# A change to a kernel

A Trainium2 kernel in raw Bass. Each change is traced through the code before it is run; then its result is given, and at the end why.

## The inputs

The reference program's inputs, by name, type and shape:

~~~text
x: float32 [64, 256, 256]
ctx_1024: float32 [64, 77, 256]
mask_BxSxS2_ik0: int32 [64, 256, 77]
g_xattn: float32 [1]
g_ffn: float32 [1]
L0_xattn_W: float32 [256, 256]
L0_xattn_b: float32 [256]
L0_ffn_weight: float32 [256, 256]
~~~

## The kernel

This version passes the check below.

~~~python
from contextlib import ExitStack
import concourse.bass as bass
from concourse import mybir
F32 = mybir.dt.float32
F32R = mybir.dt.float32r
I32 = mybir.dt.int32
ALU = mybir.AluOpType
ACT = mybir.ActivationFunctionType
AX = mybir.AxisListType
P = 128
B = 32
N = 8
R = 4
AHEAD = 5
EPS = 1e-5
ROOT = 16.0
NEG = -1e9
DMA = 16
def flamingo_block(nc: bass.Bass, x: bass.AP, ctx: bass.AP, mask: bass.AP, g_xattn: bass.AP,
                   g_ffn: bass.AP, w_q: bass.AP, b_q: bass.AP, w_ffn: bass.AP, out: bass.AP):
    NB, S, D = x.shape
    K = ctx.shape[1]
    T = S // P
    C = D // P
    assert ROOT * ROOT == D and T == 2 and C == 2 and K <= P and NB % N == 0 and 2 * C * K <= 512 and T * D <= 512
    x_rows = x.rearrange("b (p j) d -> b p j d", j=T)
    out_rows = out.rearrange("b (p j) d -> b p j d", j=T)
    mask_pairs = mask.rearrange("b (p j) k -> p b j k", j=T)
    ctx_keys = ctx.rearrange("b k d -> k b d")
    G = P // B
    H = -(-2 * K // B)
    ctx_cols = ctx.rearrange("b k (i e) -> i (b k) e", i=G)
    wq_rows = w_q.rearrange("(p c) i -> p c i", c=C)
    with ExitStack() as stack:
        def sb(name, shape, dt=F32):
            return stack.enter_context(nc.sbuf_tensor(name, shape, dt))
        def ps(name, shape):
            return stack.enter_context(nc.psum_tensor(name, shape, F32))
        def sem(name):
            return stack.enter_context(nc.semaphore(name))
        ident = sb("ident", [P, P])
        ident_r = sb("ident_r", [P, P], F32R)
        wq_raw = sb("wq_raw", [P, C, D])
        wq_c = sb("wq_c", [P, C, D])
        wf_raw = sb("wf_raw", [P, C, D])
        wf_neg = sb("wf_neg", [P, C, D])
        wf_sign = sb("wf_sign", [P, C, D])
        wf_c = sb("wf_c", [P, C, D])
        wf_t = sb("wf_t", [P, C, D], F32R)
        row_sum = sb("row_sum", [P, 2 * C])
        row_mean = sb("row_mean", [P, 2 * C])
        bq_col = sb("bq_col", [P, C])
        g_raw = sb("g_raw", [P, 2])
        g_tanh = sb("g_tanh", [P, 2])
        gate_ffn = sb("gate_ffn", [P, T])
        minus_half = sb("minus_half", [P, 2, T])
        eps = sb("eps", [P, 2, T])
        one = sb("one", [P, 1])
        first_exp = sb("first_exp", [P, 1])
        wq_copy = sb("wq_copy", [P, D])
        x_in = sb("x_in", [P, N, T, D])
        mask_in = sb("mask_in", [P, N, T, K], I32)
        ctx_v = sb("ctx_v", [K, N, D])
        ctx_sq = sb("ctx_sq", [P, 2, H, B, C])
        ctx_t = sb("ctx_t", [P, 2, C, H * B])
        m_sb = sb("m_sb", [P, C, R, K])
        xs = sb("xs", [P, R, T, D])
        xs_r = sb("xs_r", [P, 2, T, D], F32R)
        x_t = sb("x_t", [P, 2, C, S])
        neg_mask = sb("neg_mask", [P, 2, T, K])
        neg_l = sb("neg_l", [P, 2, T, K])
        neg_max = sb("neg_max", [P, R, T])
        prob = sb("prob", [P, 2, T, K])
        prob_sum = sb("prob_sum", [P, R, T])
        recip = sb("recip", [P, R, T])
        p_t = sb("p_t", [K, 2, S])
        x1 = sb("x1", [P, R, T, D])
        x1_hi = sb("x1_hi", [P, 2, C, S], F32R)
        x1_lo = sb("x1_lo", [P, 2, C, S], F32R)
        st = sb("st", [P, R, 2, T, 3])
        ve = sb("ve", [P, R, 2, T])
        rstd = sb("rstd", [P, R, 2, T])
        bias1 = sb("bias1", [P, R, T])
        c2 = sb("c2", [P, R, T])
        ffn_scaled = sb("ffn_scaled", [P, 2, D])
        y = sb("y", [P, R, T, D])
        xt_ps = ps("xt_ps", [P, C, S])
        ctx_ps = ps("ctx_ps", [P, 512])
        l_ps = ps("l_ps", [P, 512])
        pt_ps = ps("pt_ps", [P, 512])
        pv_ps = ps("pv_ps", [P, T, D])
        x1t_ps = ps("x1t_ps", [P, C, S])
        ffn_ps = [ps(f"ffn_ps{j}", [P, 512]) for j in range(T)]
        wq_loaded = sem("wq_loaded")
        bq_loaded = sem("bq_loaded")
        gates_loaded = sem("gates_loaded")
        wf_loaded = sem("wf_loaded")
        ident_ready = sem("ident_ready")
        half_ready = sem("half_ready")
        ident_r_ready = sem("ident_r_ready")
        gate_ready = sem("gate_ready")
        tanh_ready = sem("tanh_ready")
        prep_step = sem("prep_step")
        wq_mean_done = sem("wq_mean_done")
        wq_sum_done = sem("wq_sum_done")
        wq_ready = sem("wq_ready")
        wf_ready = sem("wf_ready")
        wft_psum = sem("wft_psum")
        wft_ready = sem("wft_ready")
        x_loaded = [sem(f"x_loaded{r}") for r in range(N)]
        mask_loaded = [sem(f"mask_loaded{h}") for h in range(N // 2)]
        ctx_loaded = [sem(f"ctx_loaded{h}") for h in range(N // 2)]
        y_stored = [sem(f"y_stored{r}") for r in range(R)]
        stats1_done = sem("stats1_done")
        ve_done = sem("ve_done")
        rstd_done = sem("rstd_done")
        bias1_done = sem("bias1_done")
        xs0_done = sem("xs0_done")
        xs1_done = sem("xs1_done")
        xs_moved = [sem(f"xs_moved{i}") for i in range(2)]
        negmask_done = sem("negmask_done")
        xt_psum = sem("xt_psum")
        xt_done = sem("xt_done")
        xt_half_done = sem("xt_half_done")
        l_psum = sem("l_psum")
        logits_done = sem("logits_done")
        exp_done = sem("exp_done")
        pt_psum = sem("pt_psum")
        pt_done = sem("pt_done")
        recip_done = sem("recip_done")
        pv_psum = sem("pv_psum")
        x1_done = sem("x1_done")
        stats2_done = sem("stats2_done")
        c2_done = sem("c2_done")
        x1t_psum = sem("x1t_psum")
        hi_done = sem("hi_done")
        lo_done = sem("lo_done")
        ffn_psum = sem("ffn_psum")
        ffn_scaled_done = sem("ffn_scaled_done")
        y_done = sem("y_done")
        y_last_done = sem("y_last_done")
        sq_loaded = [sem(f"sq_loaded{h}") for h in range(2)]
        keys_psum = sem("keys_psum")
        keys_done = sem("keys_done")
        m_psum = sem("m_psum")
        m_done = sem("m_done")
        def at_least(eng, s, value):
            if not isinstance(value, int) or value > 0:
                eng.wait_ge(s, value)
        def landed(t0, n, ring=N):
            return t0 * (DMA // ring) + DMA * (n // ring + 1)
        def squares(t0, n):
            return not isinstance(t0, int) or 6 <= t0 + n < NB - 2
        def sq_landed(t0, n):
            return t0 * (G * DMA // 4) + G * DMA * (n // 4 - (n % 4 == 0))
        def norm1_at(n):
            return (n - 3) % R
        def norm2_at(n):
            return (n + 2) % R
        def moves(t0, n):
            return not isinstance(t0, int) or MOVE_FIRST <= t0 + n < MOVE_END
        def moved(t0, n):
            return t0 * (DMA // 2) + DMA * ((n - MOVE_FIRST) // 2 + 1)
        def exists(t0, n):
            return not isinstance(t0, int) or 0 <= t0 + n < NB
        FIRST = N
        LAST = NB - N
        END = NB + 3
        MOVE_FIRST = 6
        MOVE_END = NB - 4
        def pipeline(eng, slot, begin=0):
            for t in range(begin, FIRST):
                slot(t - t % N, t % N)
            with eng.Fori(FIRST // N, LAST // N) as group:
                for r in range(N):
                    slot(group * N, r)
            for t in range(LAST, END):
                slot(t - t % N, t % N)
        block = stack.enter_context(nc.Block())
        @block.sync
        def _(sp):
            def load_x(t0, n):
                sp.dma_start(x_in[:, n % N], x_rows[t0 + n]).then_inc(x_loaded[n % N], DMA)
            def load_mask(t0, n):
                i = n % N
                sp.dma_start(mask_in[:, i:i + 2],
                             mask_pairs[:, bass.ds(t0 + n, 2)]).then_inc(mask_loaded[i // 2], DMA)
            def load_ctx(t0, n):
                i = n % N
                sp.dma_start(ctx_v[:, i:i + 2],
                             ctx_keys[:, bass.ds(t0 + n, 2)]).then_inc(ctx_loaded[i // 2], DMA)
            def load_squares(t0, n):
                h = n // 2 % 2
                for i in range(G):
                    keys = ctx_cols[i][bass.ds((t0 + n) * K, H * B)].rearrange("(h s) e -> s h e", s=B)
                    sp.dma_start(ctx_sq[i * B:(i + 1) * B, h].rearrange("p h r c -> p h (r c)"),
                                 keys).then_inc(sq_loaded[h], DMA)
            def move_xs(t0, n):
                i = n % 2
                sp.wait_ge(xs0_done, t0 + n + 1)
                sp.wait_ge(xs1_done, t0 + n + 1)
                sp.dma_start(xs_r[:, i].bitcast(F32), xs[:, n % R]).then_inc(xs_moved[i], DMA)
            load_x(0, 0)
            load_ctx(0, 0)
            load_x(0, 1)
            load_x(0, 2)
            load_mask(0, 0)
            load_ctx(0, 2)
            load_x(0, 3)
            sp.dma_start(wf_raw[:], w_ffn.rearrange("(c p) i -> p c i", c=C)).then_inc(wf_loaded, DMA)
            load_x(0, 4)
            load_mask(0, 2)
            def slot(t0, r):
                t = t0 + r
                if moves(t0, r + 2):
                    move_xs(t0, r + 2)
                if exists(t0, r + AHEAD):
                    at_least(sp, x1_done, t - 2)
                    load_x(t0, r + AHEAD)
                if r % 2 == 0 and exists(t0, r + 4):
                    at_least(sp, pv_psum, t - 2)
                    at_least(sp, negmask_done, t - 2)
                    load_ctx(t0, r + 4)
                    load_mask(t0, r + 4)
                    if squares(t0, r + 4):
                        at_least(sp, keys_done, t + 2)
                        load_squares(t0, r + 4)
                if exists(t0, r - 3):
                    i = (r - 3) % R
                    sp.wait_ge(y_done, t - 2)
                    sp.wait_ge(y_last_done, t - 2)
                    sp.dma_start(out_rows[t - 3], y[:, i]).then_inc(y_stored[i], DMA)
            pipeline(sp, slot)
            for i in range(R):
                sp.wait_ge(y_stored[i], DMA * (NB // R))
        @block.gpsimd
        def _(pool):
            pool.memset(ident[:], 0.0).then_inc(ident_ready, 1)
            pool.memset(one[:], 1.0 / ROOT).then_inc(half_ready, 1)
            pool.memset(minus_half[:], -0.5).then_inc(half_ready, 1)
            pool.memset(eps[:], D * EPS).then_inc(half_ready, 1)
            pool.wait_ge(ident_ready, 1)
            pool.affine_select(out=ident[:], in_=ident[:], compare_op=ALU.not_equal, fill=1.0, base=0,
                               pattern=[[-1, P]], channel_multiplier=1).then_inc(ident_ready, 1)
            pool.wait_ge(half_ready, 3)
            def add_eps(i, kinds):
                pool.tensor_tensor(ve[:, i, kinds], st[:, i, kinds, :, 2], eps[:, kinds], ALU.add).then_inc(ve_done, 1)
            def power(i, kinds, k):
                pool.wait_ge(ve_done, k)
                pool.tensor_tensor(rstd[:, i, kinds], ve[:, i, kinds], minus_half[:, kinds],
                                   ALU.pow).then_inc(rstd_done, 1)
            def bias(n):
                i = norm1_at(n)
                for j in range(T):
                    ins = pool.tensor_scalar(bias1[:, n % R, j:j + 1], st[:, i, 0, j:j + 1, 1], -1.0,
                                             rstd[:, i, 0, j:j + 1], ALU.mult, ALU.mult)
                ins.then_inc(bias1_done, 1)
            def negmask(n):
                pool.tensor_scalar(neg_mask[:, n % 2], mask_in[:, n % N], -1.0, NEG, ALU.add,
                                   ALU.mult).then_inc(negmask_done, 1)
            def norm1(n):
                pool.wait_ge(stats1_done, n + 1)
                add_eps(norm1_at(n), slice(0, 1))
                power(norm1_at(n), slice(0, 1), n + 1)
            def norm1_scaled(n):
                norm1(n)
                pool.wait_ge(rstd_done, n + 1)
                bias(n)
            norm1(0)
            norm1(1)
            pool.wait_ge(mask_loaded[0], DMA)
            negmask(0)
            negmask(1)
            norm1_scaled(2)
            norm1_scaled(3)
            pool.wait_ge(mask_loaded[1], DMA)
            pool.wait_ge(logits_done, 1)
            negmask(2)
            norm1_scaled(4)
            def last_sum(t0, n):
                i = n % R
                pool.wait_ge(ffn_scaled_done, t0 + n + 1)
                if exists(t0, n - R):
                    pool.wait_ge(y_stored[i], landed(t0, n - R, R))
                pool.tensor_tensor(y[:, i, T - 1], ffn_scaled[:, n % 2], x1[:, i, T - 1],
                                   ALU.add).then_inc(y_last_done, 1)
            def mask_there(t0, n):
                pool.wait_ge(mask_loaded[n % N // 2], landed(t0, n))
                pool.wait_ge(logits_done, t0 + n - 1)
            def slot(t0, r):
                t = t0 + r
                kinds = slice(0 if exists(t0, r + 3) else 1, 2 if exists(t0, r - 2) else 1)
                late = isinstance(t, int) and t == 2
                if late:
                    mask_there(t0, r + 1)
                    negmask(r + 1)
                    pool.wait_ge(gate_ready, 2)
                if exists(t0, r + 3):
                    pool.wait_ge(stats1_done, t + 4)
                if exists(t0, r - 2):
                    pool.wait_ge(stats2_done, t - 1)
                if kinds.start < kinds.stop:
                    add_eps(r % R, kinds)
                    power(r % R, kinds, t + 4)
                    pool.wait_ge(rstd_done, t + 4)
                if exists(t0, r - 2):
                    pool.tensor_tensor(c2[:, (r - 2) % R], rstd[:, r % R, 1], gate_ffn[:],
                                       ALU.mult).then_inc(c2_done, 1)
                if exists(t0, r + 3):
                    bias(r + 3)
                if exists(t0, r + 1) and not late:
                    mask_there(t0, r + 1)
                if exists(t0, r - 3):
                    last_sum(t0, r - 3)
                if exists(t0, r + 1) and not late:
                    negmask(r + 1)
            pipeline(pool, slot, 2)
        @block.scalar
        def _(act):
            def scale_rows(t0, n):
                act.wait_ge(bias1_done, t0 + n - 1)
                act.wait_ge(x_loaded[n % N], landed(t0, n))
                at_least(act, xt_psum, t0 + n - 3)
                for j, done in enumerate((xs0_done, xs1_done)):
                    act.activation(xs[:, n % R, j], x_in[:, n % N, j], ACT.Identity,
                                   scale=rstd[:, norm1_at(n), 0, j:j + 1],
                                   bias=bias1[:, n % R, j:j + 1]).then_inc(done, 1)
            def keys_step(pair, count):
                act.wait_ge(keys_psum, count)
                act.activation(ctx_t[:, pair, :, 0:2 * K], ctx_ps[:, 0:C * 2 * K].rearrange("p (c k) -> p c k", c=C),
                               ACT.Copy).then_inc(keys_done, 2)
            def m_step(c, pair, count, psum=ctx_ps):
                act.wait_ge(m_psum, count)
                act.activation(m_sb[:, c, 2 * pair:2 * pair + 2],
                               psum[:, 0:2 * K].rearrange("p (b k) -> p b k", b=2),
                               ACT.Copy, scale=-ROOT).then_inc(m_done, 1)
            def transposed_half(n):
                act.wait_ge(xt_psum, n + 1)
                act.activation(x_t[:, n, 0], xt_ps[:, 0], ACT.Identity, bias=one[:]).then_inc(xt_done, 1)
            act.dma_start(wq_raw[:], wq_rows).then_inc(wq_loaded, DMA)
            act.dma_start(bq_col[:], b_q.rearrange("(p c) -> p c", c=C)).then_inc(bq_loaded, DMA)
            act.wait_ge(half_ready, 3)
            act.activation(first_exp[:], one[:], ACT.Exp)
            act.dma_start(g_raw[:, 0:1], g_xattn.partition_broadcast(P)).then_inc(gates_loaded, DMA)
            act.dma_start(g_raw[:, 1:2], g_ffn.partition_broadcast(P)).then_inc(gates_loaded, DMA)
            act.wait_ge(wq_loaded, DMA)
            act.activation(wq_copy[:], wq_raw[:, 1], ACT.Copy,
                           accum_out=row_sum[:, 1:2]).then_inc(wq_sum_done, 1)
            keys_step(0, 1)
            act.wait_ge(wq_mean_done, C)
            act.activation(wq_c[:, 1], wq_raw[:, 1], ACT.Identity, bias=row_mean[:, 1:2]).then_inc(wq_ready, 1)
            m_step(0, 0, 1)
            m_step(1, 0, 2, pt_ps)
            transposed_half(0)
            def exps(t0, n):
                act.wait_ge(logits_done, t0 + n + 1)
                at_least(act, pt_psum, t0 + n - 1)
                for j in range(T):
                    ins = act.activation(prob[:, n % 2, j], neg_l[:, n % 2, j], ACT.Exp, scale=-1.0,
                                         bias=neg_max[:, n % R, j:j + 1],
                                         accum_out=prob_sum[:, n % R, j:j + 1])
                ins.then_inc(exp_done, 1)
            def transposed_p(t0, n):
                act.wait_ge(pt_psum, t0 + n + 1)
                at_least(act, pv_psum, t0 + n - 1)
                act.activation(p_t[:, n % 2], pt_ps[0:K, 0:S], ACT.Copy,
                               scale=g_tanh[0:K, 0:1]).then_inc(pt_done, 1)
            def transposed_x(t0, n):
                act.wait_ge(xt_psum, t0 + n + 1)
                at_least(act, l_psum, t0 + n - 1)
                act.activation(x_t[:, n % 2], xt_ps[:], ACT.Identity, bias=one[:]).then_inc(xt_done, 1)
            def scaled_ffn(t0, n):
                act.wait_ge(c2_done, t0 + n + 1)
                act.wait_ge(ffn_psum, t0 + n + 1)
                at_least(act, y_last_done, t0 + n - 1)
                act.activation(ffn_scaled[:, n % 2], ffn_ps[T - 1][:, 0:D], ACT.Copy,
                               scale=c2[:, n % R, T - 1:T]).then_inc(ffn_scaled_done, 1)
            def high(t0, n):
                act.wait_ge(x1t_psum, t0 + n + 1)
                at_least(act, ffn_psum, t0 + n - 1)
                act.activation(x1_hi[:, n % 2], x1t_ps[:], ACT.Copy).then_inc(hi_done, 1)
            transposed_half(1)
            exps(0, 0)
            keys_step(1, 2)
            act.wait_ge(gates_loaded, 2 * DMA)
            act.activation(g_tanh[:], g_raw[:], ACT.Tanh).then_inc(tanh_ready, 1)
            scale_rows(0, 2)
            act.wait_ge(tanh_ready, 1)
            transposed_p(0, 0)
            transposed_x(0, 2)
            exps(0, 1)
            m_step(0, 1, 3)
            m_step(1, 1, 4, ffn_ps[1])
            scale_rows(0, 3)
            def slot(t0, r):
                t = t0 + r
                second = isinstance(t, int) and t == 2
                third = isinstance(t, int) and t == 3
                if exists(t0, r - 1):
                    transposed_p(t0, r - 1)
                if second:
                    high(t0, 0)
                    act.wait_ge(wft_psum, 1)
                    for i in range(C):
                        ins = act.activation(wf_t[:, i], ffn_ps[i][:, 0:D], ACT.Copy)
                    ins.then_inc(wft_ready, 1)
                if r % 2 == 0 and exists(t0, r + 2) and not squares(t0, r + 2):
                    keys_step((r // 2 + 1) % 2, 3 if t < 4 else 4)
                if second:
                    scale_rows(t0, 4)
                if exists(t0, r + 1):
                    transposed_x(t0, r + 1)
                if third:
                    high(t0, 1)
                if exists(t0, r - 3):
                    scaled_ffn(t0, r - 3)
                if exists(t0, r - 2) and not second and not third:
                    high(t0, r - 2)
                if third:
                    scale_rows(t0, 5)
                if exists(t0, r):
                    exps(t0, r)
                if r % 2 == 0 and exists(t0, r + 2):
                    m_step(0, (r // 2 + 1) % 2, t + 3)
                if r % 2 == 1 and exists(t0, r + 1):
                    m_step(1, (r // 2 + 1) % 2, t + 3)
                if exists(t0, r + 3) and not second:
                    scale_rows(t0, r + 3)
            pipeline(act, slot, 2)
        @block.vector
        def _(dve):
            def moments(src, i, k, kind, done):
                dve.bn_stats(st[:, k, kind].rearrange("p j s -> p (j s)"),
                             src[:, i].rearrange("p j d -> p d j")).then_inc(done, 1)
            def stats1(t0, n):
                dve.wait_ge(x_loaded[n % N], landed(t0, n))
                at_least(dve, bias1_done, t0 + n - 5)
                moments(x_in, n % N, norm1_at(n), 0, stats1_done)
            step = [0]
            def prepared(ins):
                step[0] += 1
                ins.then_inc(prep_step, 1)
                return step[0]
            def scale_rows(n):
                i = norm1_at(n)
                dve.wait_ge(rstd_done, n + 1)
                for j, done in enumerate((xs0_done, xs1_done)):
                    dve.tensor_scalar(xs[:, n, j], x_in[:, n, j], st[:, i, 0, j:j + 1, 1],
                                      rstd[:, i, 0, j:j + 1], ALU.subtract, ALU.mult).then_inc(done, 1)
            def transposed_half(n):
                dve.wait_ge(xt_psum, n + 1)
                dve.tensor_scalar(x_t[:, n, 1], ffn_ps[0][:, 0:S], 1.0 / ROOT, None, ALU.add).then_inc(xt_half_done, 1)
            stats1(0, 0)
            dve.wait_ge(ident_ready, 2)
            dve.tensor_copy(ident_r[:], ident[:]).then_inc(ident_r_ready, 1)
            dve.wait_ge(wq_loaded, DMA)
            dve.wait_ge(prep_step, prepared(dve.tensor_reduce(row_sum[:, 0:1], wq_raw[:, 0], AX.X, ALU.add)))
            dve.wait_ge(bq_loaded, DMA)
            dve.wait_ge(wq_sum_done, 1)
            for c in range(C):
                dve.tensor_scalar(row_mean[:, c:c + 1], row_sum[:, c:c + 1], bq_col[:, c:c + 1], -1.0 / D,
                                  ALU.subtract, ALU.mult).then_inc(wq_mean_done, 1)
            dve.wait_ge(wq_mean_done, C)
            dve.tensor_scalar(wq_c[:, 0], wq_raw[:, 0], row_mean[:, 0:1], None, ALU.add).then_inc(wq_ready, 1)
            stats1(0, 1)
            scale_rows(0)
            transposed_half(0)
            scale_rows(1)
            stats1(0, 2)
            def signs():
                dve.wait_ge(wf_loaded, DMA)
                dve.wait_ge(prep_step, prepared(dve.tensor_scalar(wf_neg[:], wf_raw[:], 0.0, None, ALU.is_lt)))
                return prepared(dve.scalar_tensor_tensor(out=wf_sign[:], in0=wf_raw[:], scalar=0.0, in1=wf_neg[:],
                                                         op0=ALU.is_gt, op1=ALU.subtract))
            def sign_sums(k):
                dve.wait_ge(prep_step, k)
                return prepared(dve.tensor_reduce(row_sum[:, C:2 * C], wf_sign[:], AX.X, ALU.add))
            def centred_signs(k):
                dve.wait_ge(prep_step, k)
                dve.wait_ge(prep_step, prepared(dve.tensor_scalar(row_mean[:, C:2 * C], row_sum[:, C:2 * C],
                                                                  1.0 / D, None, ALU.mult)))
                for c in range(C):
                    ins = dve.tensor_scalar(wf_c[:, c], wf_sign[:, c], row_mean[:, C + c:C + c + 1], None,
                                            ALU.subtract)
                ins.then_inc(wf_ready, 1)
                dve.wait_ge(tanh_ready, 1)
                for j in range(T):
                    dve.tensor_scalar(gate_ffn[:, j:j + 1], g_tanh[:, 1:2], ROOT, None, ALU.mult).then_inc(gate_ready, 1)
            def logits_there(t):
                dve.wait_ge(l_psum, t + 1)
                dve.wait_ge(negmask_done, t + 1)
            def prob_recip(t0, n):
                dve.wait_ge(exp_done, t0 + n + 1)
                dve.reciprocal(recip[:, n % R], prob_sum[:, n % R]).then_inc(recip_done, 1)
            def logits(n):
                for j in range(T):
                    ins = dve.tensor_tensor_reduce(out=neg_l[:, n % 2, j], in0=l_ps[:, j * K:(j + 1) * K],
                                                   in1=neg_mask[:, n % 2, j], scale=1.0, scalar=3.0e38,
                                                   op0=ALU.add, op1=ALU.min,
                                                   accum_out=neg_max[:, n % R, j:j + 1])
                ins.then_inc(logits_done, 1)
            def residual1(t0, n):
                i = n % R
                dve.wait_ge(pv_psum, t0 + n + 1)
                dve.wait_ge(recip_done, t0 + n + 1)
                at_least(dve, y_last_done, t0 + n - 3)
                for j in range(T):
                    ins = dve.scalar_tensor_tensor(out=x1[:, i, j], in0=pv_ps[:, j], scalar=recip[:, i, j:j + 1],
                                                   in1=x_in[:, n % N, j], op0=ALU.mult, op1=ALU.add)
                ins.then_inc(x1_done, 1)
            def first_sum(t0, n):
                i = n % R
                dve.wait_ge(ffn_psum, t0 + n + 1)
                dve.wait_ge(c2_done, t0 + n + 1)
                if exists(t0, n - R):
                    dve.wait_ge(y_stored[i], landed(t0, n - R, R))
                dve.scalar_tensor_tensor(out=y[:, i, 0], in0=ffn_ps[0][:, 0:D], scalar=c2[:, i, 0:1], in1=x1[:, i, 0],
                                         op0=ALU.mult, op1=ALU.add).then_inc(y_done, 1)
            def stats2(t0, n):
                dve.wait_ge(x1_done, t0 + n + 1)
                at_least(dve, ve_done, t0 + n + 2)
                moments(x1, n % R, norm2_at(n), 1, stats2_done)
            def low(t0, n):
                dve.wait_ge(hi_done, t0 + n + 1)
                dve.tensor_tensor(x1_lo[:, n % 2], x1t_ps[:], x1_hi[:, n % 2].bitcast(F32),
                                  ALU.subtract).then_inc(lo_done, 1)
            logits_there(0)
            logits(0)
            transposed_half(1)
            stats1(0, 3)
            logits_there(1)
            logits(1)
            signs_step = signs()
            prob_recip(0, 0)
            sums_step = sign_sums(signs_step)
            residual1(0, 0)
            centred_signs(sums_step)
            stats1(0, 4)
            def slot(t0, r):
                t = t0 + r
                late = isinstance(t, int) and t == 2
                if exists(t0, r - 2) and not late:
                    stats2(t0, r - 2)
                if exists(t0, r + 4) and not late:
                    stats1(t0, r + 4)
                if exists(t0, r):
                    logits_there(t)
                if exists(t0, r - 1) and not late:
                    prob_recip(t0, r - 1)
                if exists(t0, r):
                    logits(r)
                if late:
                    stats1(t0, 5)
                if exists(t0, r - 3):
                    first_sum(t0, r - 3)
                if exists(t0, r - 2):
                    low(t0, r - 2)
                if late:
                    stats2(t0, 0)
                    prob_recip(t0, 1)
                if exists(t0, r - 1):
                    residual1(t0, r - 1)
                if late:
                    stats1(t0, 6)
                if r % 2 == 1 and exists(t0, r + 3) and squares(t0, r + 3):
                    h = (r + 3) // 2 % 2
                    dve.wait_ge(sq_loaded[h], sq_landed(t0, r + 3))
                    dve.wait_ge(m_psum, t + 1)
                    dve.transpose(ctx_t[:, h].rearrange("p c (h s) -> p h c s", s=B),
                                  ctx_sq[:, h].rearrange("p h r c -> p h c r")).then_inc(keys_done, 2)
            pipeline(dve, slot, 2)
        @block.tensor
        def _(pe):
            def keys_step(n):
                for c in range(C):
                    for b in range(2):
                        at = (c * 2 + b) * K
                        ins = pe.transpose(ctx_ps[:, at:at + K],
                                           ctx_v[:, n + b].rearrange("k (p c) -> k c p", c=C)[:, c],
                                           ident[0:K, 0:K])
                ins.then_inc(keys_psum, 1)
            def pair_keys(t0, n):
                pe.wait_ge(ctx_loaded[n % N // 2], landed(t0, n))
                pe.wait_ge(m_done, t0 + n)
                keys_step(n % N)
            def m_step(c, pair, keys, count, psum=ctx_ps):
                pe.wait_ge(keys_done, keys)
                if psum is ctx_ps:
                    at_least(pe, m_done, count - 1)
                for o in range(C):
                    ins = pe.matmul(psum[:, 0:2 * K], wq_c[:, o, c * P:(c + 1) * P], ctx_t[:, pair, o, 0:2 * K],
                                    start=(o == 0), stop=(o == C - 1))
                ins.then_inc(m_psum, 1)
            def warm_up(n):
                for _ in range(n):
                    pe.transpose(x1t_ps[:, 0, 0:P], ident[:], ident[:])
            def transpose_halves(n):
                pe.wait_ge(xs0_done, n + 1)
                pe.wait_ge(xs1_done, n + 1)
                for c, half in enumerate((xt_ps[:, 0], ffn_ps[0][:, 0:S])):
                    for j in range(T):
                        ins = pe.transpose(half[:, j * P:(j + 1) * P], xs[:, n, j, c * P:(c + 1) * P], ident[:])
                ins.then_inc(xt_psum, 1)
            def transpose_x(t0, n):
                if moves(t0, n):
                    pe.wait_ge(xs_moved[n % 2], moved(t0, n))
                else:
                    pe.wait_ge(xs0_done, t0 + n + 1)
                    pe.wait_ge(xs1_done, t0 + n + 1)
                at_least(pe, xt_done, t0 + n)
                for c in range(C):
                    for j in range(T):
                        if moves(t0, n):
                            ins = pe.transpose(xt_ps[:, c, j * P:(j + 1) * P].bitcast(F32R),
                                               xs_r[:, n % 2, j, c * P:(c + 1) * P], ident_r[:])
                        else:
                            ins = pe.transpose(xt_ps[:, c, j * P:(j + 1) * P],
                                               xs[:, n % R, j, c * P:(c + 1) * P], ident[:])
                ins.then_inc(xt_psum, 1)
            pe.wait_ge(ident_ready, 2)
            warm_up(16)
            pe.wait_ge(ctx_loaded[0], DMA)
            keys_step(0)
            warm_up(6)
            pe.wait_ge(wq_ready, C)
            m_step(0, 0, 2, 1)
            m_step(1, 0, 2, 2, pt_ps)
            def logits(n):
                for j in range(T):
                    for c in range(C):
                        ins = pe.matmul(l_ps[:, j * K:(j + 1) * K], x_t[:, n, c, j * P:(j + 1) * P],
                                        m_sb[:, c, n], start=(c == 0), stop=(c == C - 1))
                ins.then_inc(l_psum, 1)
            transpose_halves(0)
            warm_up(5)
            pe.wait_ge(ident_r_ready, 1)
            def transpose_p(t0, n):
                pe.wait_ge(exp_done, t0 + n + 1)
                at_least(pe, pt_done, t0 + n)
                for j in range(T):
                    ins = pe.transpose(pt_ps[0:K, j * P:(j + 1) * P], prob[:, n % 2, j], ident[:])
                ins.then_inc(pt_psum, 1)
            def values(t0, n):
                i = n % N
                pe.wait_ge(pt_done, t0 + n + 1)
                pe.wait_ge(ctx_loaded[i // 2], landed(t0, n))
                at_least(pe, x1_done, t0 + n)
                for j in range(T):
                    ins = pe.matmul(pv_ps[:, j], p_t[:, n % 2, j * P:(j + 1) * P], ctx_v[:, i],
                                    start=True, stop=True)
                ins.then_inc(pv_psum, 1)
            pe.wait_ge(xt_done, 1)
            pe.wait_ge(xt_half_done, 1)
            pe.wait_ge(m_done, 2)
            logits(0)
            transpose_halves(1)
            pair_keys(0, 2)
            warm_up(2)
            pe.wait_ge(xt_done, 2)
            pe.wait_ge(xt_half_done, 2)
            pe.wait_ge(logits_done, 1)
            logits(1)
            transpose_p(0, 0)
            warm_up(3)
            transpose_x(0, 2)
            m_step(0, 1, 4, 3)
            values(0, 0)
            m_step(1, 1, 4, 4, ffn_ps[1])
            def slot(t0, r):
                t = t0 + r
                late = isinstance(t, int) and t == 2
                if exists(t0, r + 1) and not late:
                    transpose_x(t0, r + 1)
                if exists(t0, r - 1):
                    transpose_p(t0, r - 1)
                if late:
                    warm_up(2)
                if r % 2 == 0 and exists(t0, r + 2) and not squares(t0, r + 2) and not late:
                    pair_keys(t0, r + 2)
                if exists(t0, r):
                    pe.wait_ge(xt_done, t + 1)
                    if r % 2 == 0:
                        pe.wait_ge(m_done, t + 2)
                    at_least(pe, logits_done, t)
                if exists(t0, r - 2):
                    pe.wait_ge(x1_done, t - 1)
                    at_least(pe, lo_done, t - 2)
                for j in range(T):
                    for c in range(C):
                        last = (j, c) == (T - 1, C - 1)
                        if exists(t0, r):
                            ins = pe.matmul(l_ps[:, j * K:(j + 1) * K],
                                            x_t[:, r % 2, c, j * P:(j + 1) * P], m_sb[:, c, r % R],
                                            start=(c == 0), stop=(c == C - 1))
                            if last:
                                ins.then_inc(l_psum, 1)
                        if exists(t0, r - 2):
                            ins = pe.transpose(x1t_ps[:, c, j * P:(j + 1) * P],
                                               x1[:, (r - 2) % R, j, c * P:(c + 1) * P], ident[:])
                            if last:
                                ins.then_inc(x1t_psum, 1)
                if late:
                    pe.wait_ge(wf_ready, 1)
                    for i in range(C):
                        for o in range(C):
                            ins = pe.transpose(ffn_ps[i][:, o * P:(o + 1) * P], wf_c[:, o, i * P:(i + 1) * P],
                                               ident[:])
                    ins.then_inc(wft_psum, 1)
                    pair_keys(t0, r + 2)
                if exists(t0, r - 1):
                    values(t0, r - 1)
                if late:
                    transpose_x(t0, r + 1)
                if r % 2 == 0 and exists(t0, r + 2):
                    m_step(0, (r // 2 + 1) % 2, t + 4, t + 3)
                if r % 2 == 1 and exists(t0, r + 1):
                    m_step(1, (r // 2 + 1) % 2, t + 3, t + 3)
                if exists(t0, r - 2):
                    pe.wait_ge(hi_done, t - 1)
                    at_least(pe, y_done, t - 2)
                    at_least(pe, ffn_scaled_done, t - 2)
                    if late:
                        pe.wait_ge(wft_ready, 1)
                    for n, part in enumerate((x1_hi, x1_lo)):
                        if n == 1:
                            pe.wait_ge(lo_done, t - 1)
                        for j in range(T):
                            for c in range(C):
                                ins = pe.matmul(ffn_ps[j][:, 0:D], part[:, r % 2, c, j * P:(j + 1) * P],
                                                wf_t[:, c], start=(n == 0 and c == 0),
                                                stop=(n == 1 and c == C - 1))
                    ins.then_inc(ffn_psum, 1)
            pipeline(pe, slot, 2)
_INS = ["x", "ctx_1024", "mask_BxSxS2_ik0", "g_xattn", "g_ffn", "L0_xattn_W", "L0_xattn_b", "L0_ffn_weight"]
def kernel(**inputs):
    import numpy as _np
    import concourse.bacc as _bacc
    from concourse import mybir as _mybir
    from concourse.bass_utils import run_bass_kernel_spmd as _run
    nc = _bacc.Bacc("TRN2", target_bir_lowering=False, num_devices=1)
    arrays, args = {}, []
    for name in _INS:
        a = _np.ascontiguousarray(inputs[name])
        arrays[f"in_{name}_dram"] = a
        args.append(nc.dram_tensor(f"in_{name}_dram", a.shape, _mybir.dt.from_np(a.dtype), kind="ExternalInput").ap())
    out = nc.dram_tensor("out_0_dram", inputs["x"].shape, _mybir.dt.float32, kind="ExternalOutput").ap()
    flamingo_block(nc, *args, out)
    r = _run(nc, [arrays], core_ids=[0])
    return r.results[0]["out_0_dram"]
~~~

## The check

Each version is built for the chip and then run in the instruction-level simulator with its race detector on. The run must end, and the outputs must be finite and agree with the reference within bounds. A version can fail by a data race, a semaphore race, a deadlock, NaN or inf, wrong values, a read of memory that it has not written, or a refusal by the build. The simulator fills memory that was never written with NaN and refuses most reads of bytes that still belong to an earlier tile.

## Change 1, to the kernel above

~~~diff
--- before.py
+++ after.py
@@ -55,8 +55,8 @@
         gate_ffn = sb("gate_ffn", [P, T])
         minus_half = sb("minus_half", [P, 2, T])
         eps = sb("eps", [P, 2, T])
-        one = sb("one", [P, 1])
-        first_exp = sb("first_exp", [P, 1])
+        one = sb("one", [P, T])
+        first_exp = sb("first_exp", [P, T])
         wq_copy = sb("wq_copy", [P, D])
         x_in = sb("x_in", [P, N, T, D])
         mask_in = sb("mask_in", [P, N, T, K], I32)
@@ -80,7 +80,8 @@
         st = sb("st", [P, R, 2, T, 3])
         ve = sb("ve", [P, R, 2, T])
         rstd = sb("rstd", [P, R, 2, T])
-        bias1 = sb("bias1", [P, R, T])
+        mr1 = sb("mr1", [P, R, T])
+        shift1 = sb("shift1", [P, R, T])
         c2 = sb("c2", [P, R, T])
         ffn_scaled = sb("ffn_scaled", [P, 2, D])
         y = sb("y", [P, R, T, D])
@@ -114,7 +115,8 @@
         stats1_done = sem("stats1_done")
         ve_done = sem("ve_done")
         rstd_done = sem("rstd_done")
-        bias1_done = sem("bias1_done")
+        mr1_done = sem("mr1_done")
+        shift1_done = sem("shift1_done")
         xs0_done = sem("xs0_done")
         xs1_done = sem("xs1_done")
         xs_moved = [sem(f"xs_moved{i}") for i in range(2)]
@@ -189,9 +191,9 @@
                 i = n % N
                 sp.dma_start(ctx_v[:, i:i + 2],
                              ctx_keys[:, bass.ds(t0 + n, 2)]).then_inc(ctx_loaded[i // 2], DMA)
-            def load_squares(t0, n):
+            def load_squares(t0, n, groups):
                 h = n // 2 % 2
-                for i in range(G):
+                for i in groups:
                     keys = ctx_cols[i][bass.ds((t0 + n) * K, H * B)].rearrange("(h s) e -> s h e", s=B)
                     sp.dma_start(ctx_sq[i * B:(i + 1) * B, h].rearrange("p h r c -> p h (r c)"),
                                  keys).then_inc(sq_loaded[h], DMA)
@@ -222,9 +224,11 @@
                     at_least(sp, negmask_done, t - 2)
                     load_ctx(t0, r + 4)
                     load_mask(t0, r + 4)
-                    if squares(t0, r + 4):
-                        at_least(sp, keys_done, t + 2)
-                        load_squares(t0, r + 4)
+                if r % 2 == 0 and exists(t0, r + 6) and squares(t0, r + 6):
+                    at_least(sp, keys_done, t + 4 if not isinstance(t, int) or t > 4 else 0)
+                    load_squares(t0, r + 6, range(1))
+                if r % 2 == 1 and exists(t0, r + 5) and squares(t0, r + 5):
+                    load_squares(t0, r + 5, range(1, G))
                 if exists(t0, r - 3):
                     i = (r - 3) % R
                     sp.wait_ge(y_done, t - 2)
@@ -249,12 +253,12 @@
                 pool.wait_ge(ve_done, k)
                 pool.tensor_tensor(rstd[:, i, kinds], ve[:, i, kinds], minus_half[:, kinds],
                                    ALU.pow).then_inc(rstd_done, 1)
-            def bias(n):
+            def shift(n):
                 i = norm1_at(n)
-                for j in range(T):
-                    ins = pool.tensor_scalar(bias1[:, n % R, j:j + 1], st[:, i, 0, j:j + 1, 1], -1.0,
-                                             rstd[:, i, 0, j:j + 1], ALU.mult, ALU.mult)
-                ins.then_inc(bias1_done, 1)
+                pool.tensor_tensor(mr1[:, n % R], st[:, i, 0, :, 1], rstd[:, i, 0], ALU.mult).then_inc(mr1_done, 1)
+            def shift_end(n, k):
+                pool.wait_ge(mr1_done, k)
+                pool.tensor_tensor(shift1[:, n % R], one[:], mr1[:, n % R], ALU.subtract).then_inc(shift1_done, 1)
             def negmask(n):
                 pool.tensor_scalar(neg_mask[:, n % 2], mask_in[:, n % N], -1.0, NEG, ALU.add,
                                    ALU.mult).then_inc(negmask_done, 1)
@@ -265,7 +269,8 @@
             def norm1_scaled(n):
                 norm1(n)
                 pool.wait_ge(rstd_done, n + 1)
-                bias(n)
+                shift(n)
+                shift_end(n, n - 1)
             norm1(0)
             norm1(1)
             pool.wait_ge(mask_loaded[0], DMA)
@@ -303,11 +308,13 @@
                     add_eps(r % R, kinds)
                     power(r % R, kinds, t + 4)
                     pool.wait_ge(rstd_done, t + 4)
+                if exists(t0, r + 3):
+                    shift(r + 3)
                 if exists(t0, r - 2):
                     pool.tensor_tensor(c2[:, (r - 2) % R], rstd[:, r % R, 1], gate_ffn[:],
                                        ALU.mult).then_inc(c2_done, 1)
                 if exists(t0, r + 3):
-                    bias(r + 3)
+                    shift_end(r + 3, t + 2)
                 if exists(t0, r + 1) and not late:
                     mask_there(t0, r + 1)
                 if exists(t0, r - 3):
@@ -318,13 +325,13 @@
         @block.scalar
         def _(act):
             def scale_rows(t0, n):
-                act.wait_ge(bias1_done, t0 + n - 1)
+                act.wait_ge(shift1_done, t0 + n - 1)
                 act.wait_ge(x_loaded[n % N], landed(t0, n))
                 at_least(act, xt_psum, t0 + n - 3)
                 for j, done in enumerate((xs0_done, xs1_done)):
                     act.activation(xs[:, n % R, j], x_in[:, n % N, j], ACT.Identity,
                                    scale=rstd[:, norm1_at(n), 0, j:j + 1],
-                                   bias=bias1[:, n % R, j:j + 1]).then_inc(done, 1)
+                                   bias=shift1[:, n % R, j:j + 1]).then_inc(done, 1)
             def keys_step(pair, count):
                 act.wait_ge(keys_psum, count)
                 act.activation(ctx_t[:, pair, :, 0:2 * K], ctx_ps[:, 0:C * 2 * K].rearrange("p (c k) -> p c k", c=C),
@@ -336,7 +343,7 @@
                                ACT.Copy, scale=-ROOT).then_inc(m_done, 1)
             def transposed_half(n):
                 act.wait_ge(xt_psum, n + 1)
-                act.activation(x_t[:, n, 0], xt_ps[:, 0], ACT.Identity, bias=one[:]).then_inc(xt_done, 1)
+                act.activation(x_t[:, n, 0], xt_ps[:, 0], ACT.Identity, bias=one[:, 0:1]).then_inc(xt_done, 1)
             act.dma_start(wq_raw[:], wq_rows).then_inc(wq_loaded, DMA)
             act.dma_start(bq_col[:], b_q.rearrange("(p c) -> p c", c=C)).then_inc(bq_loaded, DMA)
             act.wait_ge(half_ready, 3)
@@ -368,7 +375,7 @@
             def transposed_x(t0, n):
                 act.wait_ge(xt_psum, t0 + n + 1)
                 at_least(act, l_psum, t0 + n - 1)
-                act.activation(x_t[:, n % 2], xt_ps[:], ACT.Identity, bias=one[:]).then_inc(xt_done, 1)
+                act.activation(x_t[:, n % 2], xt_ps[:], ACT.Copy).then_inc(xt_done, 1)
             def scaled_ffn(t0, n):
                 act.wait_ge(c2_done, t0 + n + 1)
                 act.wait_ge(ffn_psum, t0 + n + 1)
@@ -434,7 +441,7 @@
                              src[:, i].rearrange("p j d -> p d j")).then_inc(done, 1)
             def stats1(t0, n):
                 dve.wait_ge(x_loaded[n % N], landed(t0, n))
-                at_least(dve, bias1_done, t0 + n - 5)
+                at_least(dve, mr1_done, t0 + n - 5)
                 moments(x_in, n % N, norm1_at(n), 0, stats1_done)
             step = [0]
             def prepared(ins):
~~~

### Trace

1. The hunks in order:
- `one`, `first_exp` become [P, T].
- `bias1` is replaced by `mr1` and `shift1`, both [P, R, T].
- Semaphore `bias1_done` is replaced by `mr1_done` and `shift1_done`.
- `load_squares` takes `groups`.
- The SP slot issues group 0 for pair r+6 on even r and groups 1..3 for r+5 on odd r; the `keys_done` wait changes.
- Pool `bias` becomes `shift` plus `shift_end`, in `norm1_scaled` and in the slot, where `shift` moves before c2.
- ACT `scale_rows` waits on `shift1_done` and reads `shift1`.
- `transposed_half` reads `one[:, 0:1]`.
- `transposed_x` becomes a plain Copy without bias.
- DVE `stats1` waits on `mr1_done`.

2. Arithmetic. Before: xs = x·rstd − mean·rstd, then x_t = xs^T + 1/16. Now shift1 = 1/16 − mean·rstd, so xs already holds the 1/16 and x_t is a Copy. `memset(one[:], 1.0 / ROOT)` fills both columns. Tiles 0 and 1 use DVE `scale_rows` without the shift, then `transposed_half`, which adds 1/16 on ACT for half 0 and on DVE for half 1. Tiles 2 and up use ACT `scale_rows` and `transposed_x`. Each tile gets the constant once. xs feeds nothing but the transposes. The moved path goes through F32R: xs is DMA'd into xs_r and transposed; PE transposes pass the values. Values hold.

3. Removed names. `bias1` and `bias1_done` were used in the pool, in ACT `scale_rows` and in DVE `stats1`; all three are changed. `first_exp[:]`, `one[:]` in the first Exp are both [P,2], shapes equal. No other `one[:]` bias remains. Memory grows by about 40 bytes per partition.

4. Pool counts. `norm1_scaled(2)`: mr1 count 1, `shift_end(2, 1)`; n=3 waits 2; n=4 waits 3. Slot t=2 handles n=5: `shift(5)` is mr1 count 4, `shift_end(5, t+2=4)`. In general n gives count n−1, and t+2 = n−1. Good. shift1 count is n−1; ACT waits `t0 + n - 1`: n=2 waits 1. Good. In the loop `t` is an expression, as with the existing `t + 4`.

5. Operand legality: `tensor_tensor(mr1[:, n % R], st[:, i, 0, :, 1], rstd[:, i, 0], ALU.mult)`: [P,2], [P,2] with stride 3, [P,2]. The same kind of access is in add_eps with `st[:, i, kinds, :, 2]`. All SBUF, so no PSUM for Pool. Subtract computes one − mr1, in0 − in1. In `scale_rows`, `shift1[:, n % R, j:j+1]` is [P,1].

6. Does `shift` read rstd after it is written? In the slot, `rstd_done` ≥ t+4 precedes it. In norm1_scaled, ≥ n+1. Did the mean in st land? stats1_done waited. `c2` also follows the rstd wait.

7. Reuse of mr1 slot n%R: `shift(n)` overwrites what `shift_end(n−4)` read. Between them Pool waits on rstd_done for tile n, whose ops come after. Is it ordered? `stats1_done ≥ n+1` waits on DVE stats1(n), which waits `mr1_done ≥ n−5` only. Another path: Pool last_sum and y_last_done carry it onward. Also `power` waits for ve_done of the same engine at later ticks. The Pool is per-core in-order: the skill's GPSIMD page says core k does its own 16 partitions of instruction N+1 after finishing its share of N, and both instructions cover the same partitions; and passing code relied on completion of subsequent pool instructions. ACT path: shift1_done(n−4) → ACT scale_rows(n−4) → xs → xt_psum → logits(n−4) → logits_done. Pool's `mask_there` at the slot before waits `logits_done ≥ t0+(r+1)−1`; at slot t'=n−4 (previous) it is n−4, meaning logits through tile n−5. Within slot n−3 before shift(n), `stats2_done ≥ t−1 = n−4`, i.e. x1 of n−5. That covers tile n−5, one short for tile n−4 by this route. But stats1(n) in DVE slot n−4 comes after logits(n−5) too. Other chain: mr1 slot n−4's reader is shift_end(n−4), followed by ACT scale_rows(n−4), then in ACT order scaled_ffn, exps. ACT does scale_rows(n−4) in slot n−7, before exps(n−6); exps(n−6) leads to exp_done, prob_recip, residual1(n−6), x1_done, stats2(n−6), stats2_done ≥ n−5. Pool waits n−4 in slot n−3. ACT having waited shift1_done ≥ n−5 for it, the chain carries shift_end(n−4). Ordered.

8. shift1 slot reuse: shift_end(n) writes where ACT scale_rows(n−4) read. The same bound applied to bias1, and step 7's chain needs scale_rows(n−4) complete: exps(n−5) is after it in ACT's in-order queue, and x1 of n−5 is awaited. shift1 is written later than bias1 relative to the same waits. Closed.

9. st reuse: stats1(n) writes st[norm1_at(n),0] = (n−3)%4, last read by tile n−4 norm. Previously readers were add_eps and bias(n−4), guarded by bias1_done ≥ n−5, which is tile n−4's count. Now the st reader is `shift`, and mr1_done ≥ n−5 is tile n−4. rstd is also read by ACT, but stats1 does not write rstd. For n=5, `at_least` 0; st slot 2 was tile 1's, kinds 0, read by add_eps(1). Previously identical guard, value 0: stats1(5) after residual1(0), logits(1), which need xs(1) via rstd_done ≥ 2. Fine.

10. rstd reuse: power(n) writes slot (n−3)%R, read by shift(n−4) on Pool and ACT scale_rows(n−4), and DVE for 0,1. Shift is earlier than bias was, and shift_end waits on it. Good.

11. Squares. squares(n): 6 ≤ n < NB−2. Group 0 for n=r+6 at even t: t=0 gives n=6 (exists and squares). But in the SP slot order, pipeline starts at 0. Wait: t=0: 0; t=2: 0; t=4: 0; t=6: t+4=10. Old wait for target n=t_old+4 was n−2; now n=t+6, n−2=t+4, same. For t=0, n=6 old wait 4; t=2, n=8 old wait 6; t=4, n=10 old wait 8 now 0.

12. Is dropping those safe? ctx_sq half h = n//2%2: n=6 → 1, n=8 → 0, n=10 → 1. n=6 and n=8 are first uses. n=10 overwrites half 1, read by the DVE transpose for n=6 at t=3 (r+3=6). Condition `not isinstance(t, int) or t > 4`: t=4 gives 0, unguarded? 13. Counts: `keys_done` rises by 2 per pair: 2 and 4 for pairs 0 and 2, 6 for pair 4 (all ACT), 8 when the DVE transpose for n=6 completes. Loading n=10 needs 8; the printed wait is dropped at t=4. What else has SP waited for by then?
- `move_xs(0, 6)`: xs0_done and xs1_done ≥ 7. ACT scale_rows(6) is at the end of slot 3, after exps(3), which needs DVE logits(3).
- load_x(9): x1_done ≥ 2, residual1(1).
- load_ctx(8): pv_psum ≥ 2, negmask_done ≥ 2.
- slot 3's store of tile 0: y_done ≥ 1, first_sum(0).

DVE slot 3 runs logits(3), first_sum(0), low(1), residual1(2), then `dve.transpose(... ctx_sq[:, h] ...)`. None of the waits reaches residual1(2) or the transpose. ACT m_step(1) in slot 3 needs m_psum 6, whose PE side needs keys_done 6 and x1_done 2, again short. So group 0's DMA writes ctx_sq[0:32, 1] with nothing ordering it after the transpose's read.

14. The same DMA increments `sq_loaded[1]`. DVE's wait for n=6 is `sq_landed(0, 6)` = 64, exactly four DMAs. The fifth DMA's 16 may count toward it, as nothing orders them; the skill's DMA page warns about two in-flight DMAs sharing a semaphore. So one missing wait opens a semaphore race too.

15. Later trips: t=6, n=12, waits 10, the n=8 transpose. Ordered. Groups 1..3 issue after group 0 on SP. Last trips: n < NB−2 restricts both halves equally. No cycle: SP in slot t waits on DVE slot t−1.

16. Ranking: the unordered write of ctx_sq half 1 against the DVE transpose is certain in the ordering graph, and DMA data lands before its semaphore increment. The semaphore hazard on sq_loaded[1] is a companion and may be reported instead. Finite wrong values are less likely, since timing would usually let the transpose run first. The forecast is a data race on ctx_sq.

Verdict before the run: it fails with a data race (chance of passing: 10 in 100).

### Result

The version failed with a data race.

~~~text
RaceCondition: Single-core race (core 0)
WRITE(ctx_sq) without proper synchronization with prior op READ(ctx_sq) which is DVE instruction #58, but this WRITE is only synchronized with DVE instructions through #54. The current op is SDMA packets on HWDGE queue of SP (qSPDynamicHW) engines 0,1,2,3,4,5,6,7,8,9,10,11,12,13,14,15 (#31 on engine 0).
Prior Instruction I-1654 : DVE StreamTranspose out=[dt.float32@ctx_t_set+320:[[640, 128], [32, 5], [160, 2], [1, 32]]] in=[dt.float32@ctx_sq_set+320:[[640, 128], [64, 5], [1, 2], [2, 32]]]  update:S[keys_done]+=2
Current Instruction I-91 :  SP DMACopy out=[dt.float32@ctx_sq_set+320:[[640, 32], [64, 5], [1, 64]]] in=[dt.float32@in_ctx_1024_dram_set+197120:[[256, 32], [8192, 5], [1, 64]]] queue=qSPDynamicHW mode=Copy oob_is_err=True cce_op=AluOpType.bypass single_packet=False ant_dge_precooked=True  update:S[sq_loaded1]+=16
~~~

## Trying a fix

Step 13 found this: I-91 is the group 0 load for n=10 at t=4, issued with no `keys_done` wait; I-1654, DVE #58, is the n=6 transpose, beyond the #54 reached. `t > 4` must admit t=4, giving 8.

~~~diff
--- before.py
+++ after.py
@@ -226,5 +226,5 @@
                     load_mask(t0, r + 4)
                 if r % 2 == 0 and exists(t0, r + 6) and squares(t0, r + 6):
-                    at_least(sp, keys_done, t + 4 if not isinstance(t, int) or t > 4 else 0)
+                    at_least(sp, keys_done, t + 4 if not isinstance(t, int) or t > 2 else 0)
                     load_squares(t0, r + 6, range(1))
                 if r % 2 == 1 and exists(t0, r + 5) and squares(t0, r + 5):
~~~

At t=4 SP waits for 8, the n=6 transpose, so the write of ctx_sq and the fifth sq_loaded1 increment both follow DVE's wait for 64. Groups 1..3 follow in SP order; t=0 and t=2 fill unused halves. No cycle: that transpose in DVE slot 3 needs loads issued by SP in slots 0 and 1. The remaining risk is a hidden fault in the Pool rewrite, where mr1 reuse looks ordered through logits_done. Chance of passing: 91 in 100.

The patched version passed the check.

The run confirms that waiting for 8 at t=4 closes the reported race, and no further fault showed; the patched version was not run on a chip. The patch cures the fault: `t > 2` changes only t=4, since this branch has even t. It gives up the unguarded issue of tile 10's group 0, which now waits for tile 6's transpose, as do SP's later commands. No other place needs mending. The forecast before the run calls the reuse of `mr1` ordered through `logits_done`, but step 7 orders it through Pool's wait for `stats2_done`; for tile 6 the `logits_done` wait, 2, reaches only tile 1's logits, which do not need `shift_end(2)`.

## Why change 1 failed

The rule is in the message: a write must be synchronized with the prior read. Before the change, SP waited for `keys_done` at `t + 2` before every load of squares: the same 8 for tile 10, but in slot 6.

A chip could compute wrong values, since the DMA may overwrite keys before the transpose reads them. The Trainium skill's DMA page says that DMA engines do not wait on semaphores, so only a wait on the issuing SP queue could hold this DMA back.

The trace in hindsight. The trace's forecast was right. Steps 12 and 13 decided it: the guard yields 0 at t=4, and SP's other waits stop short of the transpose.

Step 15's "SP in slot t waits on DVE slot t−1" is false as worded: it fits the `keys_done` wait, but the store's `y_done` wait at `t - 2` needs first_sum(t−3), in DVE slot t. Step 7's "scale_rows(n−4) in slot n−7" misses n=8, where tile 4 is scaled in slot 2, and n=9, where tile 5 is scaled in slot 3; both still precede exps(n−6). It is also false for n=6 and n=7: tiles 2 and 3 are scaled before the slots begin, after exps(0) and exps(1). There the order holds through exps(n−5), which follows the scaling and which Pool's wait for `stats2_done` at n−4 covers.

Step 14's second hazard, a fifth DMA feeding the wait for 64, is sound but unreported; the wait for 8 closes it in the patched version.

To carry over. When a prefetch into a double buffer is moved earlier and its wait is skipped for the first trips, count the first trip that reuses each half and check that the wait covers that trip and every later one.
